# A change to a kernel

A Trainium2 kernel in raw Bass. Each change is traced through the code before it is run; then its result is given, and at the end why.

## The inputs

From the reference program:

~~~python
kernel_name = 'mk_hybrid_d1_jaxref_r8_a1f707'
~~~

The reference program's inputs, by name, type and shape:

~~~text
L0_attn_a_x: float32 [8, 512, 128]
L0_attn_a_Wq: float32 [128, 128]
L0_attn_a_Wk: float32 [128, 128]
L0_attn_a_Wv: float32 [128, 128]
L0_attn_a_g_scale: float32 []
L0_attn_b_Wq: float32 [128, 1024]
L0_attn_b_Wk: float32 [128, 1024]
L0_attn_b_Wv: float32 [128, 1024]
L0_attn_b_Wo: float32 [1024, 128]
L0_attn_b_rel_bias_table: float32 [32, 16]
L0_ffn_w_router: float32 [128, 8]
L0_ffn_w1: float32 [8, 128, 512]
L0_ffn_b1: float32 [8, 512]
L0_ffn_w2: float32 [8, 512, 128]
L0_ffn_b2: float32 [8, 128]
~~~

## The kernel

This version passes the check below. Parts that the changes do not touch are left out, as marked.

~~~python
import math
from contextlib import ExitStack
import numpy as np
import concourse.bass as bass
from concourse import mybir
F32 = mybir.dt.float32
F32R = mybir.dt.float32r
BF16 = mybir.dt.bfloat16
I32 = mybir.dt.int32
ALU = mybir.AluOpType
ACT = mybir.ActivationFunctionType
AX = mybir.AxisListType
P = 128
B, S, D = 8, 512, 128
TB = S // P
NT = B * TB
N_TOK = B * S
HEADS = 16
DA = D // HEADS
VW = 32
DH = 64
PAIRS = HEADS // 2
# ... lines 23 to 25 left out
E_N, TOPK = 8, 2
# ... lines 27 to 36 left out
class Signal:
    BASE = 1
    made = []
    def __init__(self, sem, per, primed=True):
        self.sem, self.per, self.base = sem, per, self.BASE if primed else 0
        if primed:
            Signal.made.append(self)
    def at(self, b, k):
        return self.base + b * self.per + k
# ... lines 46 to 48 left out
def wait(eng, signal, b, k):
    eng.wait_ge(signal.sem, signal.at(b, k))
class Chain:
    def __init__(self, eng, sem):
        self.eng, self.sem, self.n = eng, sem, 0
# ... lines 54 to 61 left out
class NormSignals:
    def __init__(self, sem, tag):
        self.step = Signal(sem(f"ln_step_{tag}"), 2 * TB)
        self.var = Signal(sem(f"ln_var_{tag}"), 1)
        self.rstd = Signal(sem(f"ln_rstd_{tag}"), 1)
        self.ready = Signal(sem(f"xn_ready_{tag}"), TB)
def norm_buffers(sb, tag):
    return dict(stats=sb(f"ln_stats_{tag}", [P, TB, 6]), moments=sb(f"ln_moments_{tag}", [P, TB, 2]),
                var=sb(f"ln_vareps_{tag}", [P, TB]), rstd=sb(f"ln_r_{tag}", [P, TB]))
def norm_pool(nc, pool, g, sig, buf, b):
    wait(pool, sig.var, b, 1)
    nc.gpsimd.tensor_tensor(buf["rstd"][:, :], buf["var"][:, :], g["neg_half"][:, 0:TB],
                            ALU.pow).then_inc(sig.rstd.sem, 1)
class Router:
    STATS, MOMENTS, VAR, ROWS, TURNED = TB, 2 * TB, 2 * TB + 1, 3 * TB + 1, 3 * TB + 2
    TOP, SHIFTED = TURNED + 1, TURNED + 2
    FIRST, SECOND = SHIFTED + 1, SHIFTED + 7
    CHOSEN = SHIFTED + 12
    BEFORE = CHOSEN + 1 + TB
# ... lines 81 to 87 stand in the diff
        def wide(name, *lead):
            return own(name, [P, *lead, TB, E_N])
# ... lines 90 to 96 stand in the diff
        self.oh, self.prod = wide("oh", TOPK), wide("prod", TOPK)
        self.over, self.place = wide("over"), wide("place")
        self.before = own("before", [P, TB + 1, E_N])
        self.rev, self.base = own("rev", [P, E_N]), own("base", [P, E_N])
        self.token_no = own("token_no", [P, NT, 1], I32)
        self.top, self.wm, self.tot, self.rtot = [own(n, [P, TB]) for n in ("top", "wm", "tot", "rtot")]
        self.m, self.addr = own("m", [P, TOPK, TB]), own("addr", [P, TOPK, TB])
        self.slot = own("slot", [P, TOPK, TB], I32)
        self.const, self.w_in = sem(f"r_const{f}"), sem(f"r_w_in{f}")
        self.step = Signal(sem(f"r_step{f}"), self.SLOTS)
        self.pow_done = Signal(sem(f"r_pow{f}"), 1)
        self.turn_ps, self.logit_ps, self.count_ps = [Signal(sem(f"r_{n}{f}"), 1) for n in ("turn", "logits", "counts")]
        self.ex_ready = Signal(sem(f"r_ex{f}"), 1)
        self.copied = Signal(sem(f"r_copied{f}"), 1)
        self.scattered = Signal(sem(f"r_scattered{f}"), 16 * TOPK * TB, primed=False)
        self.rows_free = Signal(sem(f"r_rows_free{f}"), 1)
    def x_tile(self, b, i):
        return self.x[:, (b % self.held) * TB + i, :]
# ... lines 115 to 147 left out
    def copy_turned(self, dve, b, turned):
        wait(dve, self.turn_ps, b, 1)
        self.nc.vector.tensor_copy(self.xT[:, :], turned).then_inc(self.step.sem, 1)
    def shift(self, dve, b, logits):
        V = self.nc.vector
        wait(dve, self.logit_ps, b, 1)
# ... lines 154 to 156 left out
    def pick(self, dve, b, k):
        V, step = self.nc.vector, self.step
        values, at = ((self.ex, self.FIRST), (self.ex2, self.SECOND))[k]
# ... lines 160 to 162 left out
        wait(dve, step, b, at)
        V.tensor_tensor(self.eq[:, :, :], values[:, :, :], self.per_tile(self.m[:, k, :]), ALU.is_equal).then_inc(step.sem, 1)
        wait(dve, step, b, at + 1)
        V.tensor_tensor(self.rank[:, :, :], self.eq[:, :, :], self.per_expert(self.rev[:, :]), ALU.mult).then_inc(step.sem, 1)
        wait(dve, step, b, at + 2)
        V.tensor_reduce(self.wm[:, :], self.rank[:, :, :], AX.X, ALU.max).then_inc(step.sem, 1)
        wait(dve, step, b, at + 3)
        V.tensor_tensor(self.oh[:, k, :, :], self.per_expert(self.rev[:, :]), self.per_tile(self.wm[:, :]),
                        ALU.is_equal).then_inc(step.sem, 1)
        wait(dve, step, b, at + 4)
        if k == 0:
            V.scalar_tensor_tensor(out=self.ex2[:, :, :], in0=self.oh[:, 0, :, :], scalar=-2.0, in1=self.ex[:, :, :],
                                   op0=ALU.mult, op1=ALU.add).then_inc(step.sem, 1)
            wait(dve, step, b, at + 5)
# ... lines 177 to 217 left out
    def turn(self, pe, b, turned, free):
        wait(pe, self.step, b, self.ROWS)
        free()
        for i in range(TB):
            last = self.nc.tensor.transpose(turned[:, i * P:(i + 1) * P], self.rows[:, 0, i, 0:D], self.g["ident"][:, :])
        last.then_inc(self.turn_ps.sem, 1)
    def logits(self, pe, b, out, free):
# ... lines 225 to 227 left out
        for i in range(TB):
            last = self.nc.tensor.matmul(out[:, i * E_N:(i + 1) * E_N], self.xT[:, i * P:(i + 1) * P], self.w[:, :],
                                         start=True, stop=True)
        last.then_inc(self.logit_ps.sem, 1)
# ... lines 232 to 238 left out
    def exps(self, act, b):
        wait(act, self.step, b, self.SHIFTED)
        self.nc.scalar.activation(self.ex[:, :, :], self.shifted[:, :, :], ACT.Exp).then_inc(self.ex_ready.sem, 1)
# ... lines 242 to 261 left out
def setup(nc, g, sem):
    ident, ident_low, upper = g["ident"], g["ones"], g["upper"]
# ... lines 264 to 267 left out
    with ExitStack() as mem:
        onehot = mem.enter_context(nc.sbuf_tensor("bucket_onehot", [BUCKETS, REL], F32))
        table = mem.enter_context(nc.sbuf_tensor("bias_table", [BUCKETS, HEADS], F32))
        rows_ps = mem.enter_context(nc.psum_tensor("bias_rows_ps", [HEADS, REL], F32))
        block = mem.enter_context(nc.Block())
        @block.sync
        def _(sp):
            sp.dma_start(g["x_res"][:, :, :], g["x"].rearrange("b (t p) d -> p (b t) d", p=P)).then_inc(x_loaded, 16)
# ... lines 276 to 291 left out
        def _(pe):
            pe.wait_ge(table_in, 32)
            for q in range(2):
                last = nc.tensor.matmul(rows_ps[:, q * 512:q * 512 + 512], table[:, :],
                                        onehot[:, q * 512:q * 512 + 512], start=True, stop=True)
            last.then_inc(table_ps, 1)
        @block.gpsimd
        def _(pool):
            ch = Chain(pool, const_step)
            ch.step(nc.gpsimd.memset(blank[:, :, :], 0.0))
            ch.link(nc.gpsimd.memset(g["neg_half"][:, :], -0.5))
            nc.gpsimd.iota(blank[:, :, ROW - 1:ROW].bitcast(I32), pattern=[[0, CT], [0, 1]],
                           base=N_TOK, channel_multiplier=0).then_inc(zero_ready, 1)
            ch.step(nc.gpsimd.memset(ident[:, :], 0.0))
            ch.step(nc.gpsimd.memset(g["ones"][:, :], 1.0))
            ch.link(nc.gpsimd.memset(upper[:, :], 1.0))
            ch.step(nc.gpsimd.affine_select(out=ident[:, :], in_=ident[:, :], compare_op=ALU.not_equal,
                                            fill=1.0, base=0, pattern=[[-1, P]], channel_multiplier=1))
            ch.link(nc.gpsimd.affine_select(out=upper[:, :], in_=upper[:, :], compare_op=ALU.is_gt,
                                            fill=0.0, base=0, pattern=[[1, P]], channel_multiplier=-1))
            nc.gpsimd.memset(g["scratch"][:, :], 0.0).then_inc(g["consts_ready"], 1)
def attention_a(nc, g, sem):
    ctx = ExitStack()
    with ctx:
        def sb(name, shape, dt=F32):
            return ctx.enter_context(nc.sbuf_tensor(name, shape, dt))
# ... lines 318 to 324 stand in the diff
        xn_ready = Signal(sem("xn_ready_a"), TB)
        xn = sb("xn_a", [P, TB, D])
        xT = sb("xT_a", [D, S])
        w_raw = sb("w_raw", [P, 3, P])
        w3 = sb("w3", [P, 3 * D])
        squares = sb("squares", [P, TB * 2 * D])
        norms = sb("norms", [P, TB * 2 * HEADS])
        norms_c = sb("norms_c", [P, TB * 2 * HEADS])
        inv_norms = sb("inv_norms", [P, TB * 2 * HEADS])
        newton = sb("newton", [P, TB * 2 * HEADS])
        newton2 = sb("newton2", [P, TB * 2 * HEADS])
        qk_unit = sb("qk_unit", [P, TB, 2 * D])
        parts = sb("parts", [P, 3, 2, S], BF16)
        rest = sb("rest", [P, 2 * S])
        q_stack = sb("q_stack", [P, HEADS, S], BF16)
# ... lines 340 to 351 left out
        o_ps = ps("o_ps", S)
# ... lines 353 to 357 left out
        xT_ps = Signal(sem("xT_ps_a"), 1)
# ... lines 359 to 375 left out
        ROUTE_MORE = dict(turn=23, logits=25, exps=28, counts=31)
        ROUTE_LAST = dict(turn=13, logits=15, exps=18, counts=25)
# ... lines 378 to 387 left out
        def _(sp):
# ... lines 389 to 415 left out
            def store_x(b):
                wait(sp, res_done, b, GROUPS)
                sp.sem_inc(g["passed_sp"], 1)
                sp.dma_start(g["x_mid"].rearrange("(b t p) d -> b p t d", b=B, p=P)[bass.ds(b, 1), :, :, :].rearrange("o p t d -> (o p) t d"),
                             x_res[:, bass.ds(b * TB, TB), :]).then_inc(x_stored, 16)
# ... lines 421 to 490 left out
        def _(act):
# ... lines 492 to 497 left out
            def attend(b, before, more):
                at = ROUTE_MORE if more else ROUTE_LAST
                for c in range(NCH):
# ... lines 501 to 507 left out
                    nc.scalar.activation(probs[q % 2][:, c % 4, :], score_ps[c % 2][:, :], ACT.Exp,
# ... lines 509 to 511 left out
                    if before and c == at["exps"]:
# ... lines 513 to 520 left out
        def _(dve):
# ... lines 522 to 525 left out
            def prepare(b, stage):
                if stage == 0:
                    wait(dve, xT_ps, 0, b)
                    for i in range(TB):
# ... lines 530 to 532 left out
                        nc.vector.tensor_scalar(xn[:, i, :], x_res[:, t, :], mean, scale,
                                                ALU.subtract, ALU.mult).then_inc(xn_ready.sem, 1)
                elif stage == 1:
                    wait(dve, xT_ps, b, 1)
                    nc.vector.tensor_copy(xT[:, :], aux_ps[:, 0:S]).then_inc(xT_ready.sem, 1)
# ... lines 538 to 584 left out
            def statistics(lo, hi, n):
                for t in range(lo, hi):
                    nc.vector.bn_stats(stats[:, t, :], x_res[:, t, :]).then_inc(ln_step, 1)
# ... lines 588 to 592 left out
            def take(b, grp):
                wait(dve, av_done, b, 2 * grp + 2)
                nc.vector.tensor_copy(o_sb[:, :], o_ps[:, :]).then_inc(o_copied.sem, 1)
            def finish(b, grp):
# ... lines 597 to 604 left out
                x_part = x_res[:, bass.ds(b * TB, TB), grp * 4 * DA:(grp + 1) * 4 * DA]
# ... lines 606 to 677 left out
        def _(pe):
            pe.wait_ge(w_in, 48)
            for n in range(3):
                last = nc.tensor.transpose(t_ps[:, n * P:(n + 1) * P], w_raw[:, n, :], g["ident"][:, :])
            last.then_inc(w_ps, 1)
            pe.wait_ge(w_ready, 1)
            def prepare(b, stage):
                if stage == 0:
# ... lines 686 to 689 left out
                    for i in range(TB):
                        last = nc.tensor.transpose(aux_ps[:, i * P:(i + 1) * P], xn[:, i, :], g["ident"][:, :])
                    last.then_inc(xT_ps.sem, 1)
                elif stage == 1:
                    wait(pe, xT_ready, b, 1)
                    for i in range(TB):
                        last = nc.tensor.matmul(aux_ps[:, S + i * D:S + (i + 1) * D], xT[:, i * P:(i + 1) * P],
                                                w3[:, 2 * D:3 * D], start=True, stop=True)
                    last.then_inc(v_ps.sem, 1)
                elif stage == 2:
                    wait(pe, v_staged, b, 1)
                    for i in range(TB):
                        last = nc.tensor.matmul(aux_ps[:, i * 2 * D:(i + 1) * 2 * D], xT[:, i * P:(i + 1) * P],
                                                w3[:, 0:2 * D], start=True, stop=True)
                    last.then_inc(qk_ps.sem, 1)
                else:
                    wait(pe, unit_ready, b, 1)
                    for n in range(2):
                        for i in range(TB):
                            last = nc.tensor.transpose(aux_ps[:, n * S + i * P:n * S + (i + 1) * P],
                                                       qk_unit[:, i, n * D:(n + 1) * D], g["ident"][:, :])
                    last.then_inc(qkT_ps.sem, 1)
            def scores(b, c, before):
# ... lines 713 to 719 left out
                for n in range(2):
                    kt = half * 2 + n
                    last = nc.tensor.matmul(score_ps[c % 2][:, n * S:(n + 1) * S],
                                            k_stack[:, head, kt * P:(kt + 1) * P], q_stack[:, head, :],
                                            start=True, stop=True)
                last.then_inc(s_ready.sem, 1)
            def values(b, q, n):
# ... lines 727 to 732 left out
                for hh in range(4):
                    last = nc.tensor.matmul(o_ps[hh * VW:(hh + 1) * VW, :],
# ... lines 735 to 737 left out
                                            skip_group_check=True)
                if n == 1:
                    last.then_inc(av_done.sem, 1)
            def to_tokens(b, grp):
# ... lines 742 to 746 left out
                for i in range(TB):
                    last = nc.tensor.transpose(t_ps[:, i * P:(i + 1) * P], o_sb[:, i * P:(i + 1) * P],
                                               g["ident"][:, :])
                last.then_inc(oT_ps.sem, 1)
            turned, logits = aux_ps[:, 0:S], aux_ps[:, S:S + TB * E_N]
            counts = aux_ps[:, S + TB * E_N:S + 2 * TB * E_N]
            def attend(b, before, more):
                at = ROUTE_MORE if more else ROUTE_LAST
                for q in range(8):
# ... lines 756 to 759 left out
                    for part in range(4):
# ... lines 761 to 769 left out
                        if before and c == at["turn"]:
                            r.turn(pe, b - 1, turned, lambda: wait(pe, rest_ready, 0, b + 2) if more else None)
                        if before and c == at["logits"]:
                            r.logits(pe, b - 1, logits, lambda: None)
                        if before and c == at["counts"]:
# ... lines 775 to 787 left out
def experts(nc, g, sem, f, target):
    ctx = ExitStack()
    with ctx:
        def sb(name, shape, dt=F32):
            return ctx.enter_context(nc.sbuf_tensor(f"{name}_f{f}", shape, dt))
        def ps(name, cols):
            return ctx.enter_context(nc.psum_tensor(f"{name}_f{f}", [P, cols], F32))
        two = range(2)
# ... lines 796 to 798 left out
        rT = [sb(f"rT{n}", [D, CAP]) for n in two]
        hT = [sb(f"hT{n}", [P, HC, CAP]) for n in two]
        o_b = [sb(f"o_b{n}", [P, CT, D]) for n in two]
# ... lines 802 to 804 left out
        O_ps = [ps(f"O{n}", S) for n in two]
        rT_ps, rT_ready = sem(f"rT_ps{f}"), sem(f"rT_ready{f}")
        h_ps, h_ready = sem(f"h_ps{f}"), sem(f"h_ready{f}")
        o_ps, ob_ready, og_ready, sent = (sem(f"{n}{f}") for n in ("o_ps", "ob_ready", "og_ready", "e_sent"))
# ... lines 809 to 828 left out
        def _(pe):
            def turn(e):
# ... lines 831 to 833 left out
                for c in range(CT):
                    last = nc.tensor.transpose(T_ps[:, c * P:(c + 1) * P], rows[:, e, c, 0:D], g["ident"][:, :])
                last.then_inc(rT_ps, 1)
# ... lines 837 to 845 left out
            for e in range(E_N):
# ... lines 847 to 851 left out
                for c in range(CT):
                    for m in range(HC):
                        last = nc.tensor.matmul(O_ps[e % 2][:, c * D:(c + 1) * D], hT[e % 2][:, m, c * P:(c + 1) * P],
                                                w2[:, e, m, :], start=(m == 0), stop=(m == HC - 1))
                last.then_inc(o_ps, 1)
# ... lines 857 to 859 left out
        def _(act):
            for e in range(E_N):
# ... lines 862 to 865 left out
                if e >= 2:
                    act.wait_ge(o_ps, e - 1)
# ... lines 868 to 872 left out
        def _(dve):
            for e in range(E_N):
                dve.wait_ge(o_ps, e + 1)
# ... lines 876 to 884 left out
        def _(pool):
            for e in range(E_N):
                pool.wait_ge(og_ready, e + 1)
                if e >= 1:
                    pool.wait_ge(sent, 16 * CT * e)
                for c in range(CT):
                    nc.gpsimd.indirect_dma_start(target, bass.IndirectOffsetOnAxis(ap=rows[:, e, c, ROW - 1:ROW].bitcast(I32), axis=0),
                                                 o_g[:, e, c, :], None, bounds_check=N_TOK - 1, oob_is_err=False,
                                                 compute_op=ALU.add).then_inc(sent, 16)
            pool.wait_ge(sent, 16 * CT * E_N)
def attention_b(nc, g, sem):
    ctx = ExitStack()
    with ctx:
        def sb(name, shape, dt=F32):
            return ctx.enter_context(nc.sbuf_tensor(name, shape, dt))
# ... lines 900 to 907 stand in the diff
        xn = sb("xn_b", [P, TB, D])
        xT = sb("xT_b", [D, S])
        wq, wk, wv, wo, bias = (g["wb"][name] for name in ("wq", "wk", "wv", "wo", "bias"))
        v = sb("v_b", [P, TB, HEADS * DH])
        qT = [sb(f"qT{n}", [P, S]) for n in two]
        kT = [sb(f"kT{n}", [P, S]) for n in two]
        tile = [[sb(f"tile{m}{s}", [P, S]) for s in two] for m in range(RING)]
        inv_pad = [sb(f"inv_pad{n}", [P, 32]) for n in two]
        inv_turned = [sb(f"inv_turned{n}", [P, 32]) for n in two]
# ... lines 917 to 925 stand in the diff
        r_ps = ps("r_ps", S)
        o_ps = ps("o_psb", S)
        m_ps = ps("m_ps", S)
# ... lines 929 to 943 stand in the diff
        crossed_sw = [sem(f"crossed_sw{n}") for n in two]
        av_done = Signal(sem("av_done_b"), PAIRS)
        pad_clear = sem("pad_clear")
        inv_ready, inv_done = Signal(sem("inv_ready"), PAIRS), Signal(sem("inv_done"), PAIRS)
        inv_out = Signal(sem("inv_out"), 64 * PAIRS, primed=False)
        inv_in = [sem(f"inv_in{n}") for n in two]
        ctx_ready = Signal(sem("ctx_ready"), PAIRS)
        y_done, res_done = Signal(sem("y_done_b"), 1), Signal(sem("res_done_b"), 1)
        block = ctx.enter_context(nc.Block())
        ND = NS // 2
        LEAD, FIRST, LAST = -3, 4, 20
        X_AT = (-3, 0)
        V_AT = {(-3, 1): 0, (-1, 0): 1, (-1, 1): 2, (1, 0): 3, (3, 0): 4, (5, 0): 5, (7, 0): 6, (9, 0): 7}
        Y_AT = (3 + ND, 1)
        def pair_of(d):
            n = d // 2 + 1
            return n if d % 2 == 0 and 0 <= n < PAIRS else None
        def laps(b, s, more):
            return [(b, s)] + ([(b + 1, s - ND)] if more else [])
        turned, logits, counts = r_ps[:, :], r_ps[:, 0:TB * E_N], r_ps[:, TB * E_N:2 * TB * E_N]
        def tiles(t):
            return t.rearrange("p (t e) -> p t e", e=E_N)
        ROUTE = dict(stats=20, rows=22, turn=(23, 1), copy=23, logits=(25, 1), shift=25,
                     exps=26, pick=27, runs=28, counts=(29, 1), take=29, address=30)
        R_STEPS = range(20, 31)
        def since(eng, signal, b, k):
            if not (isinstance(b, int) and b == 0 and k <= 0):
                wait(eng, signal, b, k)
        def own(s):
            return slice(s * DH, (s + 1) * DH)
        def await_crossing(eng, b, n, done):
            times = (b * PAIRS + n) // 2 + done
            eng.wait_ge(crossed_in[n % 2], CROSS * times)
            eng.wait_ge(crossed_sw[n % 2], CROSS_SW * times)
        def strip_to(n, a, m):
# ... lines 979 to 984 stand in the diff
        def _(sp):
            prime(sp)
            x_mid = g["x_mid"].rearrange("(t p) d -> p t d", p=P)
            def load_x(b):
                if b >= HELD:
                    wait(sp, r.step, b - HELD, r.ROWS)
                    sp.wait_ge(x_out, 16 * (b - HELD + 1))
                    sp.sem_inc(g["passed_sp"], 1)
                sp.dma_start(x_tiles(b), x_mid[:, b * TB:(b + 1) * TB, :]).then_inc(x_in[b % HELD], 16)
            for b in range(HELD):
# ... lines 995 to 1001 stand in the diff
                    for m in range(STRIPS):
                        sp.dma_start(strip_to(n, a, m), strip_from(n, a, m)).then_inc(crossed_in[n % 2], 16)
            def inverse_rows(b, n):
                wait(sp, inv_done, b, n + 1)
                sp.sem_inc(g["passed_sp"], 1)
                row = g["inv_rows"][n]
                for k in range(4):
                    sp.dma_start(row.rearrange("s t (k j) -> (s t) k j", k=4)[:, k, :],
                                 inv_turned[n % 2][32 * k:32 * k + 2 * TB, :]).then_inc(inv_out.sem, 16)
                cross(b, n)
                wait(sp, inv_out, b, 64 * (n + 1))
                sp.sem_inc(g["passed_sp"], 1)
                since(sp, ctx_ready, b, n - 1)
                sp.sem_inc(g["passed_sp"], 1)
                for s in two:
                    sp.dma_start(inv_row[n % 2][own(s), :],
                                 row[s].rearrange("t p -> (t p)").unsqueeze(0).to_broadcast([DH, S])).then_inc(inv_in[n % 2], 16)
# ... lines 1019 to 1023 left out
            def batch(b, before, more):
                for n in range(1, PAIRS):
                    inverse_rows(b, n)
                    if n == 2 and before:
                        store_x(b - 1)
                    if n == 3 and before and b + 2 < B:
                        load_x(b + 2)
                if more:
                    inverse_rows(b + 1, 0)
            inverse_rows(0, 0)
            batch(0, False, True)
            for b in range(1, B - 1):
                batch(b, True, True)
            batch(B - 1, True, False)
            store_x(B - 1)
            sp.wait_ge(x_out, 16 * B)
        @block.gpsimd
        def _(pool):
# ... lines 1042 to 1048 stand in the diff
                    for m in range(STRIPS):
                        pool.dma_start(strip_to(n, a, m), strip_from(n, a, m)).then_inc(crossed_sw[n % 2], 16)
            def batch(b, before, more):
                for n in range(1, PAIRS):
                    cross(b, n)
                    if before and n == 1:
                        r.inverse_std(pool, b - 1)
                    if before and n == 2:
                        r.copy_rows(pool, b - 1)
                    if more and n == 3:
                        norm_pool(nc, pool, g, ln, lnb, b + 1)
                    if before and n == 6:
                        r.scatter(pool, b - 1)
                if before:
                    r.landed(pool, b - 1)
                if more:
# ... lines 1065 to 1077 left out
        def _(pe):
            pe.wait_ge(g["wb"]["loaded"], 16 * (4 + HEADS))
            def rows_T(b):
                wait(pe, ln.ready, b, TB)
                since(pe, qk_ready, b, 0)
                for i in range(TB):
                    last = nc.tensor.transpose(m_ps[:, i * P:(i + 1) * P], xn[:, i, :], g["ident"][:, :])
                last.then_inc(xT_ps.sem, 1)
            def make_v(b, m):
# ... lines 1087 to 1092 left out
                nc.tensor.matmul(m_ps[:, :], xT[:, i * P:(i + 1) * P], wv[:, half * S:(half + 1) * S],
                                 start=True, stop=True).then_inc(v_ps.sem, 1)
            def project(b, n, part):
                if part == 0:
                    wait(pe, v_ready, b, {0: 1, 1: 3, 2: 4, 3: 5, 4: 6, 5: 7, 6: 8, 7: 8}[n])
                    since(pe, qk_ready, b, 2 * n - 1)
                else:
                    since(pe, qk_ready, b, 2 * n)
                    if n == 0 and b >= 2:
                        wait(pe, r.step, b - 2, r.PLACE)
                    if n == 3 and b >= 1:
                        wait(pe, res_done, b - 1, 1)
                    if n in (5, 6) and b >= 1:
                        wait(pe, r.step, b - 1, {5: r.TURNED, 6: r.SHIFTED}[n])
                nc.tensor.matmul((m_ps, r_ps)[part][:, :], (wq, wk)[part][:, n * P:(n + 1) * P], xT[:, :],
                                 start=True, stop=True).then_inc(qk_ps.sem, 1)
            def scores(b, k):
                n, i = k // TB, k % TB
                if i == 0:
                    wait(pe, qk_ready, b, 2 * n + 2)
                since(pe, low_ready, b, 2 * k - 2)
                for s in two:
                    last = nc.tensor.matmul(s_ps[k % 2][s][:, :], qT[n % 2][own(s), i * P:(i + 1) * P],
                                            kT[n % 2][own(s), :], start=True, stop=True)
# ... lines 1117 to 1140 stand in the diff
                if b + 1 < B:
                    wait(pe, qk_ready, b + 1, 6)
                else:
                    wait(pe, r.step, b - 1, r.PLACE)
                for i in range(TB):
                    for n in range(PAIRS):
                        last = nc.tensor.matmul(r_ps[:, i * D:(i + 1) * D], ctxT[:, n, i * P:(i + 1) * P], wo[:, n, :],
                                                start=(n == 0), stop=(n == PAIRS - 1))
                last.then_inc(y_done.sem, 1)
            def extra(b, d, part, more):
                if (d, part) == X_AT:
                    rows_T(b)
                elif (d, part) in V_AT:
                    make_v(b, V_AT[d, part])
                elif (d, part) == Y_AT:
                    output(b)
                elif pair_of(d) is not None:
                    project(b, pair_of(d), part)
            def step(b, s, more, routed=None):
                at = laps(b, s, more)
                for part in two:
                    for e, d in at:
                        if 0 <= d < ND:
# ... lines 1164 to 1170 stand in the diff
                    if routed is not None:
                        routing(routed, s + ND, part)
                for e, d in at:
                    if d % 2 == 0 and 0 <= d - 4 < ND:
                        values(e, d // 2 - 2)
            def routing(b, d, part):
                if (d, part) == ROUTE["turn"]:
                    r.turn(pe, b, turned, lambda: wait(pe, qk_ready, b + 1, 10) if b + 1 < B else wait(pe, res_done, b, 1))
                elif (d, part) == ROUTE["logits"]:
                    r.logits(pe, b, logits, lambda: wait(pe, qk_ready, b + 1, 12) if b + 1 < B else None)
                elif (d, part) == ROUTE["counts"]:
                    r.counts(pe, b, counts, lambda: wait(pe, qk_ready, b + 1, 16) if b + 1 < B else None)
            for d in range(LEAD, LAST):
                step(0, d, d >= FIRST)
            for b in range(1, B - 1):
                for d in range(FIRST, LAST):
# ... lines 1187 to 1189 left out
            for d in R_STEPS:
                for part in two:
                    routing(B - 1, d, part)
        @block.scalar
        def _(act):
            def copy_xT(b):
                since(act, qk_ps, b, 0)
                wait(act, xT_ps, b, 1)
                nc.scalar.activation(xT[:, :], m_ps[:, :], ACT.Copy).then_inc(xT_ready.sem, 1)
            def copy_v(b, m):
                i, half = m % TB, m // TB
                if i == 0:
                    since(act, av_done, b, -PAIRS // 2 if half == 0 else 0)
                wait(act, v_ps, b, m + 1)
                nc.scalar.activation(v[:, i, half * S:(half + 1) * S], m_ps[:, :], ACT.Copy).then_inc(v_ready.sem, 1)
            def copy_qk(b, n, part):
                if part == 0:
                    since(act, s_ready, b, 4 * n - 4)
                wait(act, qk_ps, b, 2 * n + part + 1)
                nc.scalar.activation((qT, kT)[part][n % 2][:, :], (m_ps, r_ps)[part][:, :], ACT.Copy,
# ... lines 1210 to 1226 stand in the diff
                if (d, part) == X_AT:
                    copy_xT(b)
                elif (d, part) in V_AT:
                    copy_v(b, V_AT[d, part])
                elif pair_of(d) is not None:
                    copy_qk(b, pair_of(d), part)
            def step(b, s, more, routed=None):
# ... lines 1234 to 1240 stand in the diff
                            if 0 <= d < ND:
                                exps(e, 2 * d, 0)
                    for e, d in at:
                        extra(e, d, part)
                    if part == 0:
                        continue
                    for e, d in at:
                        if 0 <= d < ND:
                            exps(e, 2 * d, 1)
                            exps(e, 2 * d + 1, 0)
                            exps(e, 2 * d + 1, 1)
                if routed is not None and s + ND == ROUTE["exps"]:
                    r.exps(act, routed)
            for d in range(LEAD, LAST):
                step(0, d, d >= FIRST)
            for b in range(1, B - 1):
                for d in range(FIRST, LAST):
                    step(b, d, True, b - 1)
            for d in range(FIRST, LAST):
                step(B - 1, d, False, B - 2)
            r.exps(act, B - 1)
        @block.vector
        def _(dve):
            def norm_stats(b):
                dve.wait_ge(x_in[b % HELD], 16 * (b // HELD + 1))
                for i in range(TB):
                    nc.vector.bn_stats(lnb["stats"][:, i, :], x_tiles(b)[:, i, :]).then_inc(ln.step.sem, 1)
            def norm_moments(b):
                wait(dve, ln.step, b, TB)
                dve.sem_inc(g["passed"], 1)
                for i in range(TB):
                    nc.vector.bn_aggr(lnb["moments"][:, i, :], lnb["stats"][:, i, :]).then_inc(ln.step.sem, 1)
                wait(dve, ln.step, b, 2 * TB)
# ... lines 1274 to 1291 stand in the diff
            def block(b, k):
                n, i = k // TB, k % TB
# ... lines 1294 to 1300 stand in the diff
                wait(dve, inv_ready, b, n + 1)
                nc.vector.transpose(inv_turned[n % 2][:, :], inv_pad[n % 2][:, :]).then_inc(inv_done.sem, 1)
            def finish(b, n):
                dve.wait_ge(inv_in[n % 2], 32 * ((b * PAIRS + n) // 2 + 1))
                if n == 0:
                    wait(dve, y_done, 0, b)
                wait(dve, av_done, b, n + 1)
                nc.vector.tensor_tensor(ctxT[:, n, :], o_ps[:, :], inv_row[n % 2][:, :], ALU.mult).then_inc(ctx_ready.sem, 1)
            def residual(b):
                wait(dve, y_done, b, 1)
                x_b = x_tiles(b)
                nc.vector.tensor_tensor(x_b, x_b, r_ps[:, :].rearrange("p (t d) -> p t d", d=D), ALU.add).then_inc(res_done.sem, 1)
            def routing(b, d):
                if d == ROUTE["stats"]:
                    wait(dve, res_done, b, 1)
                    r.norm_stats(dve, b)
                    r.norm_moments(dve, b)
# ... lines 1318 to 1323 stand in the diff
                if d == ROUTE["pick"]:
                    for k in range(TOPK):
                        r.pick(dve, b, k)
                if d == ROUTE["runs"]:
                    r.run_counts(dve, b)
                    r.weigh(dve, b)
                if d == ROUTE["take"]:
                    r.take_counts(dve, b, tiles(counts))
                if d == ROUTE["address"]:
                    r.address(dve, b)
            def step(b, s, more, routed=None):
                at = laps(b, s, more)
                for e, d in at:
                    if 5 <= d < 5 + ND and d % 2 == 1:
                        finish(e, (d - 5) // 2)
                for part in two:
                    for e, d in at:
                        if 0 <= d < ND:
                            for s_ in two:
                                lowest(e, 2 * d + part, s_)
                    for e, d in at:
                        if 0 <= d - 1 < ND:
                            block(e, 2 * (d - 1) + part)
                    for e, d in at:
                        if part == 0 and 2 <= d < 2 + ND and d % 2 == 0:
                            invert(e, d // 2 - 1)
                for e, d in at:
# ... lines 1351 to 1357 left out
                if routed is not None:
                    routing(routed, s + ND)
# ... lines 1360 to 1376 left out
def build(nc, g):
    ctx = ExitStack()
    with ctx:
        def sem(name):
            return ctx.enter_context(nc.semaphore(name))
        def sb(name, shape, dt=F32):
            return ctx.enter_context(nc.sbuf_tensor(name, shape, dt))
        g["ident"] = sb("ident", [P, P])
# ... lines 1385 to 1397 left out
        g["inv_rows"] = nc.dram_tensor("inv_rows", (PAIRS, 2, TB, P), F32, kind="Internal").ap()
        g["slots"] = [nc.dram_tensor(f"slots{f}", (N_SLOT, ROW), F32, kind="Internal").ap() for f in range(2)]
        g["x_mid"] = nc.dram_tensor("x_mid", (N_TOK, D), F32, kind="Internal").ap()
        with ExitStack() as early:
            g["x_res"] = early.enter_context(nc.sbuf_tensor("x_res", [P, NT, D], F32))
            g["blank"] = early.enter_context(nc.sbuf_tensor("blank_rows", [P, CT, ROW], F32))
            g["rows"] = early.enter_context(nc.sbuf_tensor("bias_rows", [HEADS, REL], F32))
            setup(nc, g, sem)
            attention_a(nc, g, sem)
        with ExitStack() as late:
            def hold(name, shape):
                return late.enter_context(nc.sbuf_tensor(name, shape, F32))
            g["wb"] = dict(wq=hold("wq", [D, HEADS * DH]), wk=hold("wk", [D, HEADS * DH]), wv=hold("wv", [D, HEADS * DH]),
                           wo=hold("wo", [P, PAIRS, D]), bias=hold("bias", [P, HEADS, WREL]), loaded=sem("wb_in"))
# ... lines 1412 to 1444 left out
~~~

## The check

Each version is built for the chip and then run in the instruction-level simulator with its race detector on. The run must end, and the outputs must be finite and agree with the reference within bounds. A version can fail by a data race, a semaphore race, a deadlock, NaN or inf, wrong values, a read of memory that it has not written, or a refusal by the build. The simulator fills memory that was never written with NaN and refuses most reads of bytes that still belong to an earlier tile.

## Change 1, to the kernel above

~~~diff
--- before.py
+++ after.py
@@ -81,7 +81,7 @@
     GATES, TOKENS = BEFORE + 3, BEFORE + 4
     OVER, PLACE = BEFORE + 5, BEFORE + 6
     SLOTS = BEFORE + 10
-    def __init__(self, nc, g, sb, sem, f, x, held):
+    def __init__(self, nc, g, sb, sem, f, x, held, xT):
         self.nc, self.g, self.f, self.x, self.held = nc, g, f, x, held
         def own(name, shape, dt=F32):
             return sb(f"{name}_r{f}", shape, dt)
@@ -90,7 +90,7 @@
         self.stats, self.moments = own("ln_stats", [P, TB, 6]), own("ln_moments", [P, TB, 2])
         self.var, self.rstd = own("ln_vareps", [P, TB]), own("ln_r", [P, TB])
         self.rows = own("rows", [P, TOPK, TB, ROW])
-        self.xT = own("xT", [D, S])
+        self.xT = xT
         self.w = own("w_router", [D, E_N])
         self.shifted, self.ex, self.ex2, self.eq, self.rank, self.chosen = [
             wide(n) for n in ("shifted", "ex", "ex2", "eq", "rank", "chosen")]
@@ -318,7 +318,7 @@
         def ps(name, cols):
             return ctx.enter_context(nc.psum_tensor(name, [P, cols], F32))
         x_res = g["x_res"]
-        r = Router(nc, g, sb, sem, 0, x_res, B)
+        r = Router(nc, g, sb, sem, 0, x_res, B, sb("xT_r0", [D, S]))
         stats, moments = sb("ln_stats_a", [P, NT, 6]), sb("ln_moments_a", [P, NT, 2])
         var, rstd = sb("ln_vareps_a", [P, NT]), sb("ln_r_a", [P, NT])
         ln_step, ln_var, ln_rstd = sem("ln_step_a"), sem("ln_var_a"), sem("ln_rstd_a")
@@ -900,8 +900,9 @@
         def ps(name, cols):
             return ctx.enter_context(nc.psum_tensor(name, [P, cols], F32))
         two = range(2)
-        HELD, RING, BLK = 3, 4, 32
+        HELD, RING, BLK = 3, 3, 32
         STRIPS = P // BLK
+        WIDTH = TB + TB // 2
         ln = NormSignals(sem, "b")
         lnb = norm_buffers(sb, "b")
         x_ring = sb("x_ring", [P, HELD * TB, D])
@@ -917,9 +918,9 @@
         low = [sb(f"low{n}", [P, 2, TB]) for n in two]
         sums = [sb(f"sums{n}", [P, 2, TB]) for n in two]
         inv_row = [sb(f"inv_row{n}", [P, S]) for n in two]
-        pT = [sb(f"pT{n}", [P, TB, S]) for n in two]
-        blocks = [sb(f"blocks{n}", [P, STRIPS, TB, TB, BLK]) for n in two]
-        crossed = [sb(f"crossed{n}", [P, STRIPS, TB, TB, BLK]) for n in two]
+        pT = [sb(f"pT{n}", [P, TB, TB // 2, P]) for n in two]
+        blocks = [sb(f"blocks{n}", [P, STRIPS, TB, WIDTH, BLK]) for n in two]
+        crossed = [sb(f"crossed{n}", [P, STRIPS, TB, WIDTH, BLK]) for n in two]
         ctxT = sb("ctxT", [P, PAIRS, S])
         s_ps = [[ps(f"s_ps{m}{s}", S) for s in two] for m in two]
         p_ps = ps("p_ps", S)
@@ -929,15 +930,15 @@
         NS = PAIRS * TB
         x_in = [sem(f"x_in{n}") for n in range(HELD)]
         x_out = sem("x_out")
-        r = Router(nc, g, sb, sem, 1, x_ring, HELD)
+        r = Router(nc, g, sb, sem, 1, x_ring, HELD, xn[:, :, :].rearrange("p t d -> p (t d)"))
         xT_ps, xT_ready = Signal(sem("xT_ps_b"), 1), Signal(sem("xT_ready_b"), 1)
         v_ps, v_ready = Signal(sem("v_ps_b"), 2 * TB), Signal(sem("v_ready_b"), 2 * TB)
         qk_ps, qk_ready = Signal(sem("qk_ps_b"), 2 * PAIRS), Signal(sem("qk_ready_b"), 2 * PAIRS)
         s_ready = Signal(sem("s_ready_b"), NS)
         low_ready = Signal(sem("low_ready"), 2 * NS)
         p_ready = Signal(sem("p_ready_b"), 2 * NS)
-        pT_ps, pT_ready = Signal(sem("pT_ps"), NS), Signal(sem("pT_ready"), NS)
-        blocked = Signal(sem("blocked"), NS)
+        pT_ps, pT_ready = Signal(sem("pT_ps"), NS // 2), Signal(sem("pT_ready"), NS // 2)
+        blocked = Signal(sem("blocked"), PAIRS * WIDTH)
         crossed_in = [sem(f"crossed_in{n}") for n in two]
         SPLIT = STRIPS // 2
         CROSS, CROSS_SW = 16 * STRIPS * SPLIT, 16 * STRIPS * (STRIPS - SPLIT)
@@ -979,6 +980,10 @@
             return crossed[n % 2][m * BLK:(m + 1) * BLK, a, :, :, :].rearrange("p c i j -> p (c i j)")
         def strip_from(n, a, m):
             return blocks[n % 2][a * BLK:(a + 1) * BLK, m, :, :, :].rearrange("p c i j -> p (c i j)")
+        def alternate(t, odd):
+            return t[own(0), :].rearrange("p (i o q) -> p i o q", o=2, q=P)[:, :, odd, :]
+        def strips(n, kt):
+            return crossed[n % 2][:, :, kt, :, :].rearrange("p a i j -> p i a j")
         def x_tiles(b):
             return x_ring[:, (b % HELD) * TB:(b % HELD + 1) * TB, :]
         @block.sync
@@ -995,7 +1000,7 @@
                 load_x(b)
             r.load(sp)
             def cross(b, n):
-                wait(sp, blocked, b, TB * (n + 1))
+                wait(sp, blocked, b, WIDTH * (n + 1))
                 since(sp, av_done, b, n - 1)
                 sp.sem_inc(g["passed_sp"], 1)
                 for a in range(SPLIT):
@@ -1042,7 +1047,7 @@
             for n in two:
                 nc.gpsimd.memset(inv_pad[n][:, :], 0.0).then_inc(pad_clear, 1)
             def cross(b, n):
-                wait(pool, blocked, b, TB * (n + 1))
+                wait(pool, blocked, b, WIDTH * (n + 1))
                 since(pool, av_done, b, n - 1)
                 pool.sem_inc(g["passed_pool"], 1)
                 for a in range(SPLIT, STRIPS):
@@ -1117,24 +1122,26 @@
                 last.then_inc(s_ready.sem, 1)
             def turn(b, k):
                 wait(pe, p_ready, b, 2 * k + 1)
-                since(pe, pT_ready, b, k)
+                since(pe, pT_ready, b, k // 2)
                 for kt in range(TB):
                     last = nc.tensor.transpose(p_ps[:, kt * P:(kt + 1) * P],
-                                               tile[k % RING][0][:, kt * P:(kt + 1) * P], g["ident"][:, :])
+                                               tile[(b * NS + k) % RING][0][:, kt * P:(kt + 1) * P], g["ident"][:, :])
                 last.then_inc(pT_ps.sem, 1)
             def values(b, n):
                 since(pe, ctx_ready, b, n)
                 if n % TB == 0:
                     wait(pe, v_ready, b, n + TB)
-                wait(pe, pT_ready, b, TB * (n + 1))
+                wait(pe, pT_ready, b, TB // 2 * (n + 1))
                 await_crossing(pe, b, n, 1)
+                h = 2 * n
                 for kt in range(TB):
-                    moved = (pT[n % 2][:, kt, :].rearrange("p (i a j) -> p i a j", i=TB, j=BLK),
-                             crossed[n % 2][:, :, kt, :, :].rearrange("p a i j -> p i a j"))
-                    for s in two:
-                        h = 2 * n + s
-                        last = nc.tensor.matmul(o_ps[own(s), :], v[:, kt, h * DH:(h + 1) * DH], moved[s],
-                                                start=(kt == 0), stop=(kt == TB - 1), skip_group_check=True)
+                    last = nc.tensor.matmul(o_ps[own(1), :], v[:, kt, (h + 1) * DH:(h + 2) * DH], strips(n, kt)[:, 0:TB, :, :],
+                                            start=(kt == 0), stop=(kt == TB - 1), skip_group_check=True)
+                    odd = kt // 2
+                    for c in (2 * (kt % 2), 2 * (kt % 2) + 1):
+                        part = pT[n % 2][:, c, :, :] if odd else strips(n, c)[:, TB:WIDTH, :, :]
+                        last = nc.tensor.matmul(alternate(o_ps, odd), v[:, c, h * DH:(h + 1) * DH], part,
+                                                start=(c == 0), stop=(c == TB - 1), skip_group_check=True)
                 last.then_inc(av_done.sem, 1)
             def output(b):
                 wait(pe, ctx_ready, b, PAIRS)
@@ -1164,7 +1171,7 @@
                             scores(e, 2 * d + part)
                 for part in two:
                     for e, d in at:
-                        if 0 <= d - 1 < ND:
+                        if 0 <= d - 1 < ND and part == 1:
                             turn(e, 2 * (d - 1) + part)
                     for e, d in at:
                         extra(e, d, part, more)
@@ -1210,17 +1217,17 @@
                                      scale=(-1.0 / math.sqrt(DH), 1.0)[part]).then_inc(qk_ready.sem, 1)
             def copy_pT(b, k):
                 n, i = k // TB, k % TB
-                if i == 0:
+                if i == 1:
                     since(act, av_done, b, n - 1)
-                wait(act, pT_ps, b, k + 1)
-                nc.scalar.activation(pT[n % 2][:, :, i * P:(i + 1) * P], p_ps[:, :].rearrange("p (c q) -> p c q", c=TB),
+                wait(act, pT_ps, b, k // 2 + 1)
+                nc.scalar.activation(pT[n % 2][:, :, i // 2, :], p_ps[:, :].rearrange("p (c q) -> p c q", c=TB),
                                      ACT.Copy).then_inc(pT_ready.sem, 1)
             def exps(b, k, s):
                 n, i = k // TB, k % TB
                 if i == 0 and s == 0:
                     since(act, inv_ready, b, n - 1)
                 wait(act, low_ready, b, 2 * k + s + 1)
-                nc.scalar.activation(tile[k % RING][s][:, :], tile[k % RING][s][:, :], ACT.Exp,
+                nc.scalar.activation(tile[(b * NS + k) % RING][s][:, :], tile[(b * NS + k) % RING][s][:, :], ACT.Exp,
                                      bias=low[n % 2][:, s, i:i + 1], scale=-1.0,
                                      accum_out=sums[n % 2][:, s, i:i + 1]).then_inc(p_ready.sem, 1)
             def extra(b, d, part):
@@ -1234,7 +1241,7 @@
                 at = laps(b, s, more)
                 for part in two:
                     for e, d in at:
-                        if 0 <= d - 1 < ND:
+                        if 0 <= d - 1 < ND and part == 1:
                             copy_pT(e, 2 * (d - 1) + part)
                     if part == 0:
                         for e, d in at:
@@ -1274,18 +1281,26 @@
                 nc.vector.tensor_scalar_add(lnb["var"][:, :], lnb["moments"][:, :, 1], LN_EPS).then_inc(ln.var.sem, 1)
             def norm_rows(b):
                 wait(dve, xT_ps, 0, b)
+                if b >= 2:
+                    wait(dve, r.logit_ps, b - 2, 1)
                 wait(dve, ln.rstd, b, 1)
                 for i in range(TB):
                     nc.vector.tensor_scalar(xn[:, i, :], x_tiles(b)[:, i, :], lnb["moments"][:, i, 0:1],
                                             lnb["rstd"][:, i:i + 1], ALU.subtract, ALU.mult).then_inc(ln.ready.sem, 1)
+            def freed(b, k, s):
+                n, i = k // TB, k % TB
+                if s == 0 and i % 2 == 1:
+                    since(dve, pT_ps, b, k // 2 + 1)
+                else:
+                    since(dve, blocked, b, WIDTH * n + (0, 2, 3, 5)[i] + (1 + s if i % 2 == 0 else 1))
             def lowest(b, k, s):
                 n, i = k // TB, k % TB
                 h, off = 2 * n + s, (TB - 1 - i) * P
-                since(dve, (pT_ps, blocked)[s], b, k - RING + 1)
+                freed(b, k - RING, s)
                 if s == 0:
                     wait(dve, s_ready, b, k + 1)
                 dve.sem_inc(g["passed"], 1)
-                nc.vector.tensor_tensor_reduce(out=tile[k % RING][s][:, :], in0=s_ps[k % 2][s][:, :],
+                nc.vector.tensor_tensor_reduce(out=tile[(b * NS + k) % RING][s][:, :], in0=s_ps[k % 2][s][:, :],
                                                in1=bias[:, h, off:off + S], scale=1.0, scalar=3.0e38,
                                                op0=ALU.add, op1=ALU.min,
                                                accum_out=low[n % 2][:, s, i:i + 1]).then_inc(low_ready.sem, 1)
@@ -1294,7 +1309,10 @@
                 if i == 0 and b * PAIRS + n >= 2:
                     await_crossing(dve, b, n, 0)
                 wait(dve, p_ready, b, 2 * k + 2)
-                nc.vector.transpose(blocks[n % 2][:, :, :, i, :].rearrange("p m c j -> p c m j"), tile[k % RING][1][:, :]).then_inc(blocked.sem, 1)
+                for s, at in ((0, TB + i // 2), (1, i)):
+                    if s == 1 or i % 2 == 0:
+                        nc.vector.transpose(blocks[n % 2][:, :, :, at, :].rearrange("p m c j -> p c m j"),
+                                            tile[(b * NS + k) % RING][s][:, :]).then_inc(blocked.sem, 1)
             def invert(b, n):
                 wait(dve, p_ready, b, 8 * n + 8)
                 nc.vector.reciprocal(inv_pad[n % 2][:, 0:2 * TB], sums[n % 2][:, :, :].rearrange("p s t -> p (s t)")).then_inc(inv_ready.sem, 1)
@@ -1318,6 +1336,7 @@
                 if d == ROUTE["rows"]:
                     r.norm_rows(dve, b)
                 if d == ROUTE["copy"]:
+                    wait(dve, xT_ps, min(b + 1, B - 1), 1)
                     r.copy_turned(dve, b, turned)
                 if d == ROUTE["shift"]:
                     r.shift(dve, b, tiles(logits))
~~~

### Trace

1. Hunks in order.
- Router takes `xT` as an argument. `attention_a` passes a fresh `xT_r0`.
- `attention_b`: RING 4 to 3, and `WIDTH = 6`.
- `pT` becomes [P,4,2,128]; `blocks` and `crossed` get 6 query slots.
- Router 1's `xT` is a view of `xn`.
- `pT_ps`, `pT_ready` count 16 per batch; `blocked` counts 48.
- New helpers `alternate` and `strips`.
- Both `cross` functions wait for `WIDTH*(n+1)`.
- `turn`/`copy_pT` run for odd k only; tile slot is `(b*NS+k)%RING`.
- `values` is rewritten on bank `o_ps`.
- `norm_rows` waits on `logit_ps`; new `freed`; `block` issues one or two transposes; routing "copy" waits on `xT_ps`.

2. Router view. `xn` is declared before `r`; `xn[:, :, :].rearrange("p t d -> p (t d)")` is [128,512], contiguous, the shape of the old [D,S]. In `attention_a` the name and shape are unchanged.

3. Space per partition. Blocks and crossed: 4 buffers from 8192 to 12288, +16384. pT: 2 from 8192 to 4096, -8192. Tiles: -4096. Router xT: -2048. Net +2048. Printed total, with WREL 896 (from off 384 + 512) and ROW near 130 assumed:
- weights and bias 12288+4096+57344 = 73728
- `attention_b` buffers 125728
- router 1 about 6400
- ident, ones, upper about 1550

Sum about 207400, against about 208 KiB, the size the Trainium skill's SBUF page gives as usable. Some 5.5 KB remains. Lines 1385 to 1397 are left out, so small extra constants remain unknown; a modest residual risk.

4. Do the `blocked` counts match? `block` for one n issues: i=0, s=0 (1), s=1 (2); i=1, s=1 (3); i=2, s=0 (4), s=1 (5); i=3, s=1 (6). `freed` gives `(0, 2, 3, 5)[i]` plus 1+s or 1: 1,2; 3; 4,5; 6. Equal. Per batch 8*6 = 48 = `PAIRS * WIDTH`. `cross` for n waits 6(n+1), the last of the pair.

5. Ring edges. Batch 0, k=0: `freed(0,-3,s)` has n=-1, i=1; counts -1 (pT_ps) and -3 (blocked) are skipped by `since`. k=3 waits blocked 1 (s=0) and 2 (s=1), matching k=0 in slot 0. Batch 1, k=0 is global 32, slot 2; the previous user is global 29, i.e. batch 0 k=29, odd. `pT_ps.at(1,-1)` is the 15th turn, and k=29 is turn 29//2+1 = 15. For s=1, `WIDTH*(-1)+2+1 = -3`, i.e. 45 of 48; k=29 is n=7, i=1: 42+3 = 45. Middle trip k=10: predecessor 7, turn 4, blocked 6+6 = 12. All agree. The batches here are Python ints, so the modulus folds.

6. Can the DVE wait on its own later transpose? In step d, part 0, `lowest(2d)` needs block 2d-3, issued in step d-1 part 1. Part 1, `lowest(2d+1)` needs block 2d-2, issued in step d part 0, just before. Across the lap, s=16 part 1: `lowest(b+1,1)` needs batch b k=30, block at s=16 part 0. Issued earlier in every case.

7. Does the shorter ring close a cycle through PE? `lowest(2d,0)` needs turn 2d-3, in PE step d-1 part 1. That turn needs `p_ready` of exps in ACT step d-2, and `pT_ready` of copy 2d-5, ACT step d-2. PE scores in step d-1 reach `scores(2d-1)`, needing lows to 2d-3, from DVE step d-2. Between them lies only extra part 0: project part 0 waits on `v_ready` and `qk_ready`, fed by ACT part 0 and earlier steps. ACT copies its turn in part 1 after its own part 0 extra, in the same order as PE. The other part-0 item, `rows_T` at s=13, needs `norm_rows`. The old code's `lowest(2d+1)` at step 14 already needed the turn behind it, and only block and invert lie between that point and the new one, so `norm_rows` is issued no later than step 13. No cycle.

8. Tile hazards. Even i, s=0 is read only by the DVE transpose after `wait(dve, p_ready, b, 2 * k + 2)`; odd i, s=0 only by PE. `freed` selects exactly that reader. ACT's in-place exp precedes both readers through `p_ready`, so the overwrite is ordered after it as well.

9. p_ps and pT. `turn` of k=1 waits `pT_ready` 0, k=3 waits 1; `copy_pT` waits 1 and 2. The free check for pT[n%2] moved to i==1, the first copy of a pair, with `av_done` n-1, which is values n-2. `values` waits 2(n+1). Slot i//2 is 0 and 1 for i=1, 3; both written before reading.

10. Do the operands of `values` match? `alternate(o_ps, odd)` is [64,2,128] at columns i*256+odd*128, query tiles odd and odd+2. For odd=1, pT[:, c, :, :] is [128,2,128] holding tiles 1, 3. For odd=0, `strips(n, c)[:, TB:WIDTH]` is [128,2,4,32], slots 4, 5 holding tiles 0, 2. Both have 256 columns. A 4-D moving operand with a flatter output was already used. Output stays in one bank; the stationary is v for key tile c, head 2n, 64 columns. Head 2n+1 keeps slots 0 to 3 into partitions 64-127.

11. Does the second `start` destroy the first group? The Trainium skill's PSUM page says a first matmul clears bits, not data, over the whole bank on the written quadrants. Trips: kt=0 issues odd=0 c=0 (start), 1; kt=1 issues c=2, 3 (stop); kt=2 issues odd=1 c=0 (start), 1; kt=3 c=2, 3. The even group is finished before the odd group starts, so its data stay. The interleaved `own(1)` group lies in quadrants 2, 3, untouched. Suspicion closed by `odd = kt // 2`.

12. The last matmul carries `av_done`. The Trainium skill's TensorE page says matmuls complete in program order, so the `own(1)` part is complete too.

13. Crossing layout: strips copy contiguous (c i j) of 4*6*32 on both sides; transposes write slot `at`, all six written before the crossing. Reuse of `blocks` is guarded by `await_crossing` at i==0, before either transpose.

14. Alias of xn. `copy_turned(b)` runs at s=7 of batch b+1 and waits `xT_ps` of b+1, so `rows_T(b+1)` has read xn. `norm_rows(b+2)` waits `logit_ps` of b, so logits have read the turned rows. Could `norm_rows(b+2)` come before the copy? Its placement is left out (1351-1357), but it waits `ln.rstd`, which pool produces after `cross(b+1,3)`, which needs block k=15 on DVE at step 8. So it falls after s=7. Logits at s=9 need nothing later from DVE than the copy and step-8 lows, so the new wait is met. Last batch: min gives B-1, and `xT_ps(B-1)` was met long before. `copy_turned(b)` after logits(b-1) is ordered by DVE's own wait in `shift`.

15. Weighing. No count, shape or ordering fault survives. The riskiest new access is the shared xn/xT buffer, closed by `wait(dve, r.logit_ps, b - 2, 1)` and `wait(dve, xT_ps, min(b + 1, B - 1), 1)`. The remaining doubt is the 2 KiB growth against unseen constants. Forecast: the version passes.

Verdict before the run: it passes the check (chance of passing: 85 in 100).

### Result

The version passed the check. It also gave the right result on a Trainium2 chip.

## Why change 1 passed

A near version failed with a data race:

~~~text
RaceCondition: Single-core race (core 0)
WRITE(tile01) without proper synchronization with prior op WRITE(tile01) which is Activation instruction #423, but this WRITE is only synchronized with Activation instructions through #420.
Prior Instruction I-11772 : ACT Activation wait:S[low_ready]>=63 out=[dt.float32@tile01_set:[[512, 128], [1, 512]], dt.float32@sums1_set+6:[[8, 128], [1, 1]]] in=[dt.float32@tile01_set:[[512, 128], [1, 512]], dt.float32@low1_set+6:[[8, 128], [1, 1]], -1, 0] func=ActivationFunctionType.Exp  update:S[p_ready_b]++1
[cut]
~~~

From that version to this one (the hunks that bear on the fault; 2 others are left out):

~~~diff
--- before.py
+++ after.py
@@ -1124,5 +1126,5 @@
                 for kt in range(TB):
                     last = nc.tensor.transpose(p_ps[:, kt * P:(kt + 1) * P],
-                                               tile[k % RING][0][:, kt * P:(kt + 1) * P], g["ident"][:, :])
+                                               tile[(b * NS + k) % RING][0][:, kt * P:(kt + 1) * P], g["ident"][:, :])
                 last.then_inc(pT_ps.sem, 1)
             def values(b, n):
@@ -1225,5 +1228,5 @@
                     since(act, inv_ready, b, n - 1)
                 wait(act, low_ready, b, 2 * k + s + 1)
-                nc.scalar.activation(tile[k % RING][s][:, :], tile[k % RING][s][:, :], ACT.Exp,
+                nc.scalar.activation(tile[(b * NS + k) % RING][s][:, :], tile[(b * NS + k) % RING][s][:, :], ACT.Exp,
                                      bias=low[n % 2][:, s, i:i + 1], scale=-1.0,
                                      accum_out=sums[n % 2][:, s, i:i + 1]).then_inc(p_ready.sem, 1)
@@ -1298,5 +1301,5 @@
                     wait(dve, s_ready, b, k + 1)
                 dve.sem_inc(g["passed"], 1)
-                nc.vector.tensor_tensor_reduce(out=tile[k % RING][s][:, :], in0=s_ps[k % 2][s][:, :],
+                nc.vector.tensor_tensor_reduce(out=tile[(b * NS + k) % RING][s][:, :], in0=s_ps[k % 2][s][:, :],
                                                in1=bias[:, h, off:off + S], scale=1.0, scalar=3.0e38,
                                                op0=ALU.add, op1=ALU.min,
@@ -1310,5 +1313,5 @@
                     if s == 1 or i % 2 == 0:
                         nc.vector.transpose(blocks[n % 2][:, :, :, at, :].rearrange("p m c j -> p c m j"),
-                                            tile[k % RING][s][:, :]).then_inc(blocked.sem, 1)
+                                            tile[(b * NS + k) % RING][s][:, :]).then_inc(blocked.sem, 1)
             def invert(b, n):
                 wait(dve, p_ready, b, 8 * n + 8)
~~~

Most fragile is the three-slot ring at a batch boundary. 32 blocks per batch is not a multiple of 3, so the slot must follow the running index, as in `tile[(b * NS + k) % RING]`. Batch 1 block 0 is then index 32, slot 2, last used by block 29. `freed(b, k - RING, s)` names that block: turn 15, or `blocked` 45 of batch 0.

The near version wrote `tile[k % RING]`. There batch 1 block 0 takes slot 0, last used by block 30, while `freed` still waits for block 29. The message agrees. `S[low_ready]>=63` with base 1 is `2 * k + s + 1` = 62, so block 30, s=1. `tile01` is slot 0, s=1, and `sums1` offset 6 is n=7, i=2. The ordering reaches Activation #420, not #423. The later writer is cut; likely `lowest(1, 0, 1)`. With RING 4 the fault could not arise, as 4 divides 32. The rule comes from the code.

A second danger: the two s=0 groups of `values` share one bank and quadrants and each begins with its own `start`, so they must not be interleaved. The PSUM page of the Trainium skill says the second `first_mm` clears the first's bits. `odd = kt // 2` finishes one group before the other starts.

The trace in hindsight. The forecast was right, by sound reasons: step 5 decided it, recounting slot 2, turn 15 and `blocked` 45 at the batch boundary; steps 4, 8 and 11 close the other large risks.

Step 7 is false in "The other part-0 item": besides `project` and `rows_T`, `V_AT` puts `make_v` at part 0 for (-1, 0), (1, 0), (3, 0), (5, 0), (7, 0) and (9, 0). Its waits are partly left out, so the step's deadlock argument is incomplete; the run settles that no cycle exists.

Step 3 rested on an assumed ROW and unseen constants; the build accepted the space. Step 14 inferred the unprinted placement of `norm_rows`; the race-free run agrees with it.

To carry over. When a ring's depth stops dividing the blocks per batch, index its slots by the running count and check at the batch boundary that the free-wait names the slot's true previous user.
